# A change to a kernel

A Trainium2 kernel in raw Bass. Each change is traced through the code before it is run; then its result is given, and at the end why.

## The inputs

From the reference program:

~~~python
kernel_name = 'mk_xattn_seq_d2_seqx_r8_d16588'
_drawn_inputs = setup_inputs
def setup_inputs(seed: int=0):
    np.random.seed(seed)
    _w = jnp.asarray
    def _rec_inputs():
        import jax
        import jax.numpy as jnp
        _rk = jax.random.key(seed)
        x = -0.0002928 + 1 * jax.random.normal(jax.random.fold_in(_rk, 1), (8, 100, 128), jnp.float32)
        _lenS = 100 - jax.random.randint(jax.random.fold_in(_rk, 7), (8,), 0, max(1, 100 // 4) + 1, jnp.int32)
        _lenS2 = 1444 - jax.random.randint(jax.random.fold_in(_rk, 8), (8,), 0, max(1, 1444 // 4) + 1, jnp.int32)
        _ctx_1024P = jax.random.normal(jax.random.fold_in(_rk, 11), (8, 16, 128), jnp.float32)
        _ctx_1024c = jax.random.dirichlet(jax.random.fold_in(_rk, 511), 0.3 * jnp.ones((16,), jnp.float32), (8, 1444))
        _ctx_1024t = jnp.einsum('bsk,bkd->bsd', _ctx_1024c, _ctx_1024P)
        _ctx_1024t = _ctx_1024t * jax.lax.rsqrt(jnp.mean(jnp.square(_ctx_1024t)) + 1e-12) * 0.953939
        ctx_1024 = -1.39393e-06 + 0.999914 * (_ctx_1024t + 0.3 * jax.random.normal(jax.random.fold_in(_rk, 611), (8, 1444, 128), jnp.float32))
        return (x, ctx_1024)
    x, ctx_1024 = _rec_inputs()
    def _L0_xattn_setup():
        import jax, jax.numpy as jnp
        import numpy as np
        B, Q, KV = (2, 256, 256)
        D_MODEL = 128
        N_HEADS = 16
        D_KV = 64
        EPS = 1e-06
        key = jax.random.key(seed)
        ks = jax.random.split(key, 7)
        s = 0.02
        return {'hidden_states': jax.random.normal(ks[0], (B, Q, D_MODEL), jnp.float32), 'key_value_states': jax.random.normal(ks[1], (B, KV, D_MODEL), jnp.float32), 'wq': jax.random.normal(ks[2], (D_MODEL, N_HEADS * D_KV), jnp.float32) * s, 'wk': jax.random.normal(ks[3], (D_MODEL, N_HEADS * D_KV), jnp.float32) * s, 'wv': jax.random.normal(ks[4], (D_MODEL, N_HEADS * D_KV), jnp.float32) * s, 'wo': jax.random.normal(ks[5], (N_HEADS * D_KV, D_MODEL), jnp.float32) * s, 'norm_w': jnp.ones((D_MODEL,), jnp.float32)}
    _L0_xattn_all = _L0_xattn_setup()
    _L0_xattn_in = {k: v for k, v in _L0_xattn_all.items() if k in ('wq', 'wk', 'wv', 'wo', 'norm_w')}
    del _L0_xattn_all
    def _L1_xattn_setup():
        import jax, jax.numpy as jnp
        import numpy as np
        B, SR, SF, D = (8, 256, 256, 128)
        key = jax.random.key(seed)
        k1, k2 = jax.random.split(key)
        H_real = jax.random.normal(k1, (B, SR, D), dtype=jnp.float32)
        H_fake = jax.random.normal(k2, (B, SF, D), dtype=jnp.float32)
        return {'H_real': H_real, 'H_fake': H_fake}
    _L1_xattn_all = _L1_xattn_setup()
    _L1_xattn_in = {k: v for k, v in _L1_xattn_all.items() if k in ()}
    del _L1_xattn_all
    return {'x': x, 'ctx_1024': ctx_1024, 'L0_xattn_wq': _L0_xattn_in['wq'], 'L0_xattn_wk': _L0_xattn_in['wk'], 'L0_xattn_wv': _L0_xattn_in['wv'], 'L0_xattn_wo': _L0_xattn_in['wo'], 'L0_xattn_norm_w': _L0_xattn_in['norm_w']}
def setup_inputs(seed=0):
    import zlib
    import numpy as np
    out = dict(_drawn_inputs(seed))
    spreads = {'L0_xattn_norm_w': (1.0, 0.6)}
    factors = {'L0_xattn_wq': 2.854, 'L0_xattn_wk': 2.956}
    for name, (base, spread) in spreads.items():
        noise = np.random.default_rng([zlib.crc32(name.encode()), seed]).standard_normal(out[name].shape)
        drawn = base * np.exp(spread * noise) if base else spread * noise
        out[name] = jnp.asarray(drawn.astype(out[name].dtype))
    for name, factor in factors.items():
        out[name] = (out[name] * factor).astype(out[name].dtype)
    return out
~~~

## The kernel

This version passes the check below. Parts that the changes do not touch are left out, as marked.

~~~python
from contextlib import ExitStack
import concourse.bass as bass
from concourse import mybir
F32 = mybir.dt.float32
F32R = mybir.dt.float32r
ALU = mybir.AluOpType
ACT = mybir.ActivationFunctionType
AX = mybir.AxisListType
EPS = 1e-6
DH = 64
P = 128
QD = 32
def bass_two_cross_attentions(nc, x, ctx_in, wq, wk, wv, wo, norm_w, out):
    B, Q, D = x.shape
    S = ctx_in.shape[1]
    H = wq.shape[1] // DH
    HP = H // 2
    R = H * Q
    FULL = S // P
    TAIL = S - FULL * P
    TW = TAIL + 1
    MAIN = FULL * P
# ... lines 23 to 29 left out
    ODD = ITEMS.index(LATE) // 2
    CHUNKS = [(0, 512), (512, 512), (1024, S - 1024)]
    NC = len(CHUNKS)
    TURN_SLOTS = [(0, 4), (4, 4), (8, 3)]
    DMA_LAG, HI_LAG, LO_LAG, PV_LAG = 3, 5, 5, 7
    ACT_MOVES = [(3, 2), (3, 3)]
    TOTAL = STEPS * B + 2 * ODD + PV_LAG + 2
    LAST_LATE = STEPS * B + ITEMS.index(LATE)
# ... lines 38 to 48 left out
    for step in range(STEPS * (B + 1)):
        UPTO.append((UPTO[-1] if UPTO else 0) + (item_at(step) is not None))
    def upto(step):
        return 0 if step < 0 else UPTO[min(step, len(UPTO) - 1)]
    GROUPS = [(b, g) for b in range(B + 1) for g in range(NG)
              if item_at(STEPS * b + 2 * g) is not None or item_at(STEPS * b + 2 * g + 1) is not None]
# ... lines 55 to 57 left out
    def number(group):
        return GROUPS.index(group)
    def tiles(group, piece):
        b, g = group
        there = [t for t in range(2) if item_at(STEPS * b + 2 * g + t) is not None
# ... lines 63 to 67 left out
    def landed_value(group, piece):
        same = [k for k in GROUPS if number(k) % 2 == number(group) % 2 and k <= group and tiles(k, piece)]
        return 16 * 8 * len(same)
    UNITS = []
    for b, g in GROUPS:
        if g != ODD:
            UNITS.append(("pair", b, g))
# ... lines 75 to 79 left out
    def unit_no(unit):
        return UNITS.index(unit) + 1
    def last_unit_no(group):
        b, g = group
        if g != ODD:
            return unit_no(("pair", b, g))
        return unit_no(("last", b, g)) if b < B else unit_no(("late", b - 1, g))
    def product_at(step):
        group, half = group_at(step, PV_LAG)
        if group is None:
            return None
        b, g = group
        if g != ODD:
            return ("pair", b, g), half, 2
        unit = ("late", b - 1, g) if half == 0 else ("last", b, g)
        return (unit, 0, 1) if unit in UNITS else None
    def finished_at(step):
        had = product_at(step - 1)
        return had[0] if had is not None and had[1] == had[2] - 1 else None
    OUT_HEADS = {(4, "B"): range(0, 4), (5, "B"): range(4, 8), (6, "B"): range(8, 12), (7, "A"): range(12, 16)}
    OUT_STEP = 7
    ROW_STEP = 8
# ... lines 102 to 107 stand in the diff
    LO_STEPS = [5, 6]
    CTX0_LO_STEPS = [1, 2]
    STACK_STEP = 4
    LOAD_STEP = 7
    STORE_STEP = 5
# ... lines 113 to 120 stand in the diff
        elif (s, place) in EVEN_PAIRS and b < B:
            yield "pair", b, EVEN_PAIRS[s, place]
        if (s, place) == (FIN_STEP, "A") and b >= 2:
            yield "final", b - 2, 0
        if (s, place) == (OUT_STEP, "A") and 1 <= b <= B:
            yield "out", b - 1, 0
        if (s, place) == (ROW_STEP, "A") and 1 <= b <= B:
            yield "rows", b - 1, 0
        if s in CTX_STEPS and place == "A" and b + 1 < B:
            yield "ctx", b + 1, CTX_STEPS.index(s)
    USES = [use for step in range(TOTAL) for place in "AB" for use in bank_uses(step, place)]
    def use_no(use):
        return USES.index(use) + 1
    HI_USES = [use for use in USES if use[0] in ("pair", "ctx")]
    def hi_no(use):
        return HI_USES.index(use) + 1
    def head_cols(h):
        at = (h % 2) * HP + h // 2
        return slice(P * at, P * (at + 1))
    with ExitStack() as stack:
        def sb(name, shape, dt=F32):
            return stack.enter_context(nc.sbuf_tensor(name, shape, dt))
        def sem(name):
            return stack.enter_context(nc.semaphore(name))
        ident = sb("ident", [P, P])
        lo_rows = sb("lo_rows", [P, 1])
        hi_rows = sb("hi_rows", [P, 1])
        norm_col = sb("norm_col", [P, 1])
        x_T = sb("x_T", [P, B * Q])
        xn_T = sb("xn_T", [P, B * Q])
        wqk = sb("wqk", [P, H * D])
        wvo = sb("wvo", [P, H * D])
        q_hi = sb("q_hi", [P, 2, R], F32R)
        q_lo = sb("q_lo", [P, 2, R], F32R)
# ... lines 155 to 176 left out
        with ExitStack() as early:
            def staged(name, shape):
                return early.enter_context(nc.sbuf_tensor(name, shape, F32))
            wq_sb = staged("wq_sb", [P, H * DH])
            wk_sb = staged("wk_sb", [P, H * DH])
            x_sq = staged("x_sq", [P, B, D])
            wqT = staged("wqT", [P, HP * D])
            wkT = staged("wkT", [P, HP * D])
            x_rows = staged("x_rows", [P, B, D])
            xn_rows = staged("xn_rows", [P, B, D])
            stats = staged("stats", [P, 7, B])
            staged("gap", [P, H * D - 7 * B])
            wv_sb = staged("wv_sb", [P, H * DH])
            wo_sb = staged("wo_sb", [P, HP, D])
            wvT = staged("wvT", [P, HP * D])
# ... lines 192 to 195 left out
            return LO_REGIONS[number(group) % 3]
        def hi_region(group):
            return HI_REGIONS[number(group) % 2]
        def ps(name, banks):
            return stack.enter_context(nc.psum_tensor(name, [P, banks, 512], F32))
# ... lines 201 to 212 stand in the diff
        wvo_loaded = sem("wvo_loaded")
        norm_loaded = sem("norm_loaded")
        ctx_loaded = sem("ctx_loaded")
        consts_begun = sem("consts_begun")
        consts_ready = sem("consts_ready")
        ident_begun = sem("ident_begun")
        ident_ready = sem("ident_ready")
        x_squared = sem("x_squared")
        x_meansq = sem("x_meansq")
        x_root = sem("x_root")
        x_newton = sem("x_newton")
        xn_ready = sem("xn_ready")
# ... lines 225 to 240 stand in the diff
        pair0_made = sem("pair0_made")
        pair0_hi = sem("pair0_hi")
        pair0_lo = sem("pair0_lo")
        scored = sem("scored")
        maxed = sem("maxed")
# ... lines 246 to 262 left out
        bank_read = sem("bank_read")
# ... lines 264 to 274 left out
        def of_pair(q, j):
            return q[:, :, 2 * Q * j:2 * Q * (j + 1)].rearrange("p a (h q) -> p h a q", h=2)
        def in_bank(bank):
            return bank[:, 0:4 * Q].rearrange("p (h a q) -> p h a q", h=2, a=2)
# ... lines 279 to 281 left out
        def ps_main(bank, c):
            return bank[:, 0:P * TURN_SLOTS[c][1]].rearrange("p (j b i) -> p j b i", b=4, i=QD)
        def cT_tail(cT):
            return cT[:, MAIN:S]
        def ps_tail(bank):
            return bank[:, P * TURN_SLOTS[NC - 1][1]:P * TURN_SLOTS[NC - 1][1] + TAIL]
        def score_tile(step, m):
            at = NC * (step % 2)
            return ps_s[0:m, at:at + NC, :].rearrange("p b n -> p (b n)")[:, 0:S]
        def move(group, a, k):
            t0, nt = tiles(group, a // 2)
            src = blocks[QD * a:QD * (a + 1), number(group) % 2, k, t0:t0 + nt, :, :]
            dst = turned_p[QD * k:QD * (k + 1), lo_region(group), 2 * a + t0:2 * a + t0 + nt, :, :]
            return dst.rearrange("p t s j -> p (t s j)").bitcast(F32), src.rearrange("p t s j -> p (t s j)")
# ... lines 296 to 301 left out
        def _(sp):
            def load_ctx(b):
                main = ctx_in[b:b + 1, 0:MAIN, :].rearrange("a (p j) d -> p (a j) d", j=FULL)
                sp.dma_start(ctx_raw[:, 0:FULL, :], main).then_inc(ctx_loaded, 16)
                for k in range(3):
                    sp.dma_start(ctx_raw[k * TW:k * TW + TAIL, FULL, :], ctx_in[b, MAIN:S, :])\
                        .then_inc(ctx_loaded, 16)
            sp.dma_start(x_rows[0:Q, :, :], x.rearrange("b q d -> q b d")).then_inc(x_loaded, 16)
            for i in range(2):
                half = slice(512 * i, 512 * (i + 1))
                sp.dma_start(wq_sb[:, half], wq[:, half]).then_inc(wq_loaded[i], 16)
                sp.dma_start(wk_sb[:, half], wk[:, half]).then_inc(wk_loaded[i], 16)
                if i == 0:
                    sp.dma_start(norm_col[:, :], norm_w.rearrange("(d a) -> d a", a=1)).then_inc(norm_loaded, 16)
                    sp.wait_ge(consts_begun, 1)
                    load_ctx(0)
            sp.dma_start(wv_sb[:, :], wv).then_inc(wvo_loaded, 16)
            sp.dma_start(wo_sb[:, :, :], wo.rearrange("(g e) d -> e g d", e=P)).then_inc(wvo_loaded, 16)
            def spread(group):
                b, g = group
                n = number(group)
                sp.wait_ge(block_turned, 2 * upto(STEPS * b + 2 * g + 1))
# ... lines 324 to 333 stand in the diff
                            sp.dma_start(*move(group, a, k)).then_inc(landed[a // 2][n % 2], 16)
            for step in range(TOTAL):
                b, s = divmod(step, STEPS)
                group, half = group_at(step, DMA_LAG)
                if group is not None and half == 0:
                    spread(group)
                if s == LOAD_STEP and b + 1 < B:
                    if b:
                        sp.wait_ge(bank_made, use_no(("ctx", b, NC - 1)))
                    else:
                        sp.wait_ge(ctx0_turned, NC)
                    sp.wait_ge(c_lo_done, 2 * (b + 1))
                    sp.wait_ge(stack_steps, 3 * (b + 1))
                    load_ctx(b + 1)
                if s == STORE_STEP and b >= 2:
                    sp.wait_ge(bank_read, use_no(("final", b - 2, 0)))
                    sp.dma_start(out[b - 2, :, :], result[0:Q, :]).then_inc(stored, 16)
            sp.wait_ge(bank_read, use_no(("final", B - 1, 0)))
            sp.dma_start(out[B - 1, :, :], result[0:Q, :]).then_inc(stored, 16)
            sp.wait_ge(stored, 16 * B)
        @block.gpsimd
        def _(pool):
            pool.memset(ident[:, :], 0.0).then_inc(ident_begun, 1)
            pool.wait_ge(ident_begun, 1)
            pool.affine_select(out=ident[:, :], in_=ident[:, :], compare_op=ALU.not_equal, fill=1.0,
# ... lines 359 to 382 left out
            def stack_tail(b):
                raw = ctx_raw[:, FULL, :]
                dst = c_hi[b % 2][:, FULL, :]
                pool.tensor_copy(tail_a[:, :].bitcast(F32R), raw).then_inc(stack_steps, 1)
                pool.wait_ge(stack_steps, 3 * b + 1)
                pool.tensor_tensor(dst, raw, tail_a[:, :], ALU.subtract).then_inc(stack_steps, 1)
# ... lines 389 to 391 left out
                pool.tensor_scalar(dst, dst.bitcast(F32), lo_rows[:, 0:1], None, ALU.mult)\
                    .then_inc(tail_masked, 1)
                pool.wait_ge(tail_masked, 2 * (b + 1))
                pool.tensor_tensor(dst, tail_a[:, :], dst.bitcast(F32), ALU.add)\
# ... lines 396 to 398 left out
            def split_tail(step):
                item = item_at(step)
                if item is None:
# ... lines 402 to 404 left out
                src = probs[step % 2][0:m, MAIN:S + 1]
                pool.wait_ge(inverted, k)
                for c in range(2):
                    pool.tensor_copy(t[0:m, c * TW:(c + 1) * TW].bitcast(F32R), src).then_inc(tail_hi, 1)
                pool.wait_ge(tail_hi, 2 * k)
                pool.tensor_tensor(t[0:m, 2 * TW:3 * TW].bitcast(F32R), src, t[0:m, 0:TW],
                                   ALU.subtract).then_inc(tail_split, 1)
            def take_remainder(group, piece):
                if group is None or tiles(group, piece) is None:
# ... lines 414 to 423 left out
            for step in range(TOTAL):
                b, s = divmod(step, STEPS)
                split_tail(step - 1)
                if step in CTX0_LO_STEPS:
                    ctx_lo(0, CTX0_LO_STEPS.index(step))
                if s in LO_STEPS and 1 <= b < B:
                    ctx_lo(b, LO_STEPS.index(s))
# ... lines 431 to 436 left out
                if s == ROW_STEP and 1 <= b < B:
                    pool.wait_ge(bank_read, use_no(("out", b - 1, 0)))
                    pool.tensor_copy(x1_hi[:, :], x1_T[:, :]).then_inc(x1_hi_done, 1)
                    pool.wait_ge(x1_hi_done, b)
                    pool.tensor_tensor(x1_lo[:, :], x1_T[:, :], x1_hi[:, :].bitcast(F32),
# ... lines 442 to 453 stand in the diff
                act.activation(wqk[:, 512 * i:512 * (i + 1)], bank, ACT.Copy,
# ... lines 455 to 484 stand in the diff
                    what, bb, k = use
                    if what == "pair":
                        act.wait_ge(bank_made, use_no(use))
                        act.activation(of_pair(q_hi, k), in_bank(ps_m[:, 0]), ACT.Copy).then_inc(bank_hi, 1)
                    elif what == "ctx":
                        act.wait_ge(bank_made, use_no(use))
                        t = act.activation(cT_main(cT_hi[bb % 2], k), ps_main(ps_m[:, 0], k), ACT.Copy)
                        if k == NC - 1:
                            t = act.activation(cT_tail(cT_hi[bb % 2]), ps_tail(ps_m[:, 0]), ACT.Copy)
                        t.then_inc(bank_hi, 1)
            def exponential(step):
                item = item_at(step)
                if item is None:
# ... lines 498 to 504 left out
            def spread_one(group, half):
                if group is None or tiles(group, 1) is None:
                    return
                b, g = group
                n = number(group)
                if half == 0:
                    act.wait_ge(block_turned, 2 * upto(STEPS * b + 2 * g + 1))
# ... lines 512 to 518 stand in the diff
                    return
                n = number(group)
                act.wait_ge(landed[piece][n % 2], landed_value(group, piece))
                if n >= 2:
                    act.wait_ge(product, last_unit_no(GROUPS[n - 2]))
                act.activation(of_piece(hi_region(group), group, piece, RUN),
                               of_piece(lo_region(group), group, piece, RUN).bitcast(F32), ACT.Copy)\
                    .then_inc(rounded, 1)
            def round_ctx(b, part):
                j0, j1 = SPLIT_SLOTS[part]
                act.activation(c_hi[b % 2][:, j0:j1, :], ctx_raw[:, j0:j1, :], ACT.Copy).then_inc(c_hi_done, 1)
            def copy_part(unit):
                first, w = {"pair": (2 * P, 2 * P), "late": (P, Q), "last": (2 * QD, 4 * QD)}[unit[0]]
                act.wait_ge(product, unit_no(unit))
# ... lines 533 to 555 stand in the diff
                    if s == SPLIT_STEPS[0]:
                        act.wait_ge(ctx_loaded, 64 * (b + 1))
# ... lines 558 to 571 stand in the diff
            dve.tensor_tensor(x_sq[0:Q, :, :], x_rows[0:Q, :, :], x_rows[0:Q, :, :], ALU.mult)\
                .then_inc(x_squared, 1)
            dve.wait_ge(x_squared, 1)
            dve.tensor_reduce(stats[0:Q, 0, :], x_sq[0:Q, :, :], AX.X, ALU.add).then_inc(x_meansq, 1)
            dve.wait_ge(x_meansq, 1)
# ... lines 577 to 590 left out
            dve.tensor_tensor(stats[0:Q, 5, :], stats[0:Q, 4, :], stats[0:Q, 3, :], ALU.mult)\
                .then_inc(x_newton, 1)
            dve.wait_ge(x_newton, 5)
            for i in range(B):
                dve.tensor_scalar(xn_rows[0:Q, i, :], x_rows[0:Q, i, :], stats[0:Q, 5, i:i + 1], None,
# ... lines 596 to 609 stand in the diff
                    if what == "pair":
                        dve.wait_ge(bank_hi, hi_no(use))
                        lo_part(of_pair(q_lo, k), in_bank(ps_m[:, 0]), of_pair(q_hi, k)).then_inc(bank_read, 1)
                    elif what == "ctx":
                        dve.wait_ge(bank_hi, hi_no(use))
                        hi, lo = cT_hi[bb % 2], cT_lo[bb % 2]
                        t = lo_part(cT_main(lo, k), ps_main(ps_m[:, 0], k), cT_main(hi, k))
                        if k == NC - 1:
                            t = lo_part(cT_tail(lo), ps_tail(ps_m[:, 0]), cT_tail(hi))
# ... lines 619 to 625 stand in the diff
                            dve.wait_ge(x1_hi_done, B)
                            lo_part(x1_lo[:, :], x1_T[:, :], x1_hi[:, :]).then_inc(x1_split, 1)
                    elif what == "rows":
                        dve.wait_ge(bank_made, use_no(use))
                        dve.tensor_copy(x1_rows[0:Q, :], ps_m[0:Q, 0, 0:D]).then_inc(bank_read, 1)
                    elif what == "final":
                        dve.wait_ge(bank_made, use_no(use))
                        dve.wait_ge(late_inverted, bb + 1)
                        if bb:
                            dve.wait_ge(stored, 16 * bb)
                            dve.wait_ge(bank_read, use_no(("rows", bb, 0)))
                        dve.scalar_tensor_tensor(out=result[0:Q, :], in0=ps_m[0:Q, 0, 0:D],
                                                 scalar=late_rinv[0:Q, 0:1],
                                                 in1=x1_rows[0:Q, :], op0=ALU.mult, op1=ALU.add)\
                            .then_inc(bank_read, 1)
            def take_out(unit):
                what, b, g = unit
                dve_count = unit_no(unit)
                if what == "late":
                    dve.wait_ge(product_part, dve_count)
                    dve.tensor_tensor(late_T[:, :], ps_o[:, 0, 0:Q], o_part[:, 0:Q], ALU.add)\
                        .then_inc(product_out, 1)
                    return
                if g == 0 and b:
                    dve.wait_ge(bank_made, use_no(("out", b - 1, 0)))
                if what == "pair":
                    dve.wait_ge(product_part, dve_count)
                    r0 = P * ITEMS[2 * g]
                    a_by_t = [v.rearrange("p (a t j) -> p a t j", a=4, t=2)
                              for v in (ps_o[:, 0, 0:2 * P], o_part[:, :])]
                    dve.tensor_tensor(o_norm[:, r0:r0 + 2 * P].rearrange("p (t a j) -> p a t j", a=4, t=2), *a_by_t,
                                      ALU.mult).then_inc(o_normed, 1)
                else:
                    dve.wait_ge(product_part, dve_count)
                    w = 2 * QD
                    dve.tensor_tensor(o_part[:, 0:w], ps_o[:, 0, 0:w], o_part[:, 0:w], ALU.add)\
# ... lines 662 to 665 left out
            def maximum(step):
                item = item_at(step)
                if item is None:
# ... lines 669 to 673 left out
            def turn_blocks(step):
                item = item_at(step)
                if item is None:
# ... lines 677 to 681 left out
                dst = blocks[0:m, n % 2, :, t, :, :].rearrange("p k s j -> p k (s j)")
                if n >= 2:
                    for piece in range(2):
                        if tiles(GROUPS[n - 2], piece) is not None:
                            dve.wait_ge(landed[piece][n % 2], landed_value(GROUPS[n - 2], piece))
                dve.wait_ge(exped, upto(step))
                dve.transpose(dst[:, :, 0:FULL * QD],
# ... lines 689 to 691 left out
                dve.transpose(dst[:, :, FULL * QD:RUN], tails[step % 2][0:m, :].rearrange("p (k n) -> p k n", k=4))\
                    .then_inc(block_turned, 1)
            def invert(step):
                item = item_at(step)
                if item is None:
# ... lines 697 to 702 left out
            for step in range(TOTAL):
# ... lines 704 to 707 left out
                read_bank(step, "A")
                if step:
                    turn_blocks(step - 1)
                unit = finished_at(step + 1)
                if unit is not None:
                    take_out(unit)
                read_bank(step, "B")
# ... lines 715 to 755 stand in the diff
                    t = pe.transpose(dst[:, P * (j - j0):P * (j - j0 + 1)], ctx_raw[:, j, :], ident[:, :])
                if c == NC - 1:
# ... lines 758 to 771 stand in the diff
                    return
                b, s = divmod(step, STEPS)
                m = rows(item)
                need(pe, exped, upto(step - 2))
                if item == LATE:
                    pe.wait_ge(x1_hi_done, b)
                    pe.wait_ge(x1_split, b)
                    a_hi, a_lo = x1_hi[:, :], x1_lo[:, :]
# ... lines 780 to 795 stand in the diff
                    dst = ps_s[0:m, NC * (step % 2) + c, 0:w]
                    pe.matmul(dst, a_hi, cT_hi[cp][:, c0:c0 + w], start=True, stop=False)
                    pe.matmul(dst, a_hi, cT_lo[cp][:, c0:c0 + w], start=False, stop=False)
                    t = pe.matmul(dst, a_lo, cT_hi[cp][:, c0:c0 + w], start=False, stop=True)
                t.then_inc(scored, 1)
            def bank_free(use):
                need(pe, bank_read, use_no(use) - 1)
            def write_bank(step, place):
                b, s = divmod(step, STEPS)
                for use in bank_uses(step, place):
# ... lines 806 to 813 stand in the diff
                        if k == 0:
                            pe.wait_ge(ctx_loaded, 64 * (bb + 1))
                        turn_ctx(ps_m[:, 0], k).then_inc(bank_made, 1)
                    elif what == "rows":
                        bank_free(use)
                        pe.transpose(ps_m[0:Q, 0, 0:D], x1_T[:, :], ident[:, :]).then_inc(bank_made, 1)
                    elif what == "final":
                        bank_free(use)
                        pe.wait_ge(product_out, unit_no(("late", bb, ODD)) - normed_before(("late", bb, ODD)))
                        pe.transpose(ps_m[0:Q, 0, 0:D], late_T[:, :], ident[:, :]).then_inc(bank_made, 1)
                heads = OUT_HEADS.get((s, place))
                if heads and 1 <= b <= B:
                    use = ("out", b - 1, 0)
                    if heads[0] == 0:
                        bank_free(use)
                    pe.wait_ge(o_normed, NG * b if heads[-1] == H - 1 else NG * (b - 1) + NG - 2)
                    for h in heads:
                        t = pe.matmul(ps_m[:, 0, 0:Q], wvo[:, head_cols(h)], o_norm[:, Q * h:Q * (h + 1)],
                                      start=(h == 0), stop=(h == H - 1))
                    if heads[-1] == H - 1:
                        t.then_inc(bank_made, 1)
            def normed_before(unit):
                return len([u for u in UNITS[:unit_no(unit)] if u[0] != "late"])
# ... lines 837 to 843 stand in the diff
                if had[0] == "late":
                    pe.wait_ge(product_out, unit_no(had) - normed_before(had))
                else:
                    pe.wait_ge(o_normed, normed_before(had))
            def products(step):
                had = product_at(step)
                if had is None:
                    return
                unit, part, parts = had
                what, bb, g = unit
                group = (bb + 1, g) if what == "late" else (bb, g)
                cp = bb % 2
                lo, hi = lo_region(group), hi_region(group)
                todo = []
                if what == "pair":
                    dst = ps_o[:, 0, 0:2 * P]
                    for j in range(FULL):
                        todo += [(dst, c_hi[cp][:, j, :], turned_p[:, hi, :, j, :]),
                                 (dst, c_lo[cp][:, j, :], turned_p[:, hi, :, j, :]),
                                 (dst, c_hi[cp][:, j, :], turned_p[:, lo, :, j, :])]
                    todo.append((dst, c_hi[cp][:, FULL, :], turned_p[:, hi, :, FULL, :]))
                    rinv = (ps_o[:, 0, 2 * P:4 * P], rinv_ones[:, :], turned_p[:, hi, :, FULL, :])
                else:
                    t, nq = (0, 4) if what == "late" else (1, 2)
                    w = QD * nq
                    both = ps_o[:, 0, 0:2 * w]
                    own = ps_o[:, 0, 0:w] if hi < lo else ps_o[:, 0, w:2 * w]
                    at, by = min(hi, lo), abs(hi - lo)
                    for j in range(FULL):
                        todo += [(both, c_hi[cp][:, j, :], turned_p[:, at:at + by + 1:by, t:t + 2 * nq:2, j, :]),
                                 (own, c_lo[cp][:, j, :], turned_p[:, hi, t:t + 2 * nq:2, j, :])]
                    todo.append((own, c_hi[cp][:, FULL, :], turned_p[:, hi, t:t + 2 * nq:2, FULL, :]))
                    rinv = (ps_o[:, 0, 2 * w:3 * w], rinv_ones[:, :], turned_p[:, hi, t:t + 2 * nq:2, FULL, :])
                cut = [len(todo) * k // parts for k in range(parts + 1)]
                if part == 0:
                    pe.wait_ge(remainder, pieces_to(group))
                    out_waits(unit)
                    if g == 0:
                        pe.wait_ge(c_lo_done, 2 * (bb + 1))
                        pe.wait_ge(stack_steps, 3 * (bb + 1))
                    if what != "late":
                        pe.matmul(*rinv, start=True, stop=True)
                for i in range(cut[part], cut[part + 1]):
                    t = pe.matmul(*todo[i], start=(i == 0), stop=(i == len(todo) - 1))
                if part == parts - 1:
# ... lines 889 to 926 stand in the diff
    import numpy as _np
    import concourse.bacc as _bacc
    from concourse import mybir as _mybir
    from concourse.bass_utils import run_bass_kernel_spmd as _run
    nc = _bacc.Bacc("TRN2", target_bir_lowering=False, num_devices=1)
# ... lines 932 to 936 left out
    for i, (shape, dtype) in enumerate(_OUTS):
# ... lines 938 to 942 left out
~~~

## The check

Each version is built for the chip and then run in the instruction-level simulator with its race detector on. The run must end, and the outputs must be finite and agree with the reference within bounds. A version can fail by a data race, a semaphore race, a deadlock, NaN or inf, wrong values, a read of memory that it has not written, or a refusal by the build. The simulator fills memory that was never written with NaN and refuses most reads of bytes that still belong to an earlier tile.

## Change 1, to the kernel above

~~~diff
--- before.py
+++ after.py
@@ -102,6 +102,7 @@
     FIN_STEP = 4
     CTX_STEPS = [11, 12, 13]
     ODD_PAIRS = {(2, "A"): 0, (3, "A"): 1, (8, "B"): 2, (9, "A"): 3, (10, "A"): 4, (10, "B"): 5}
+    FIRST_PAIRS = {1: 2, 2: 3, 5: 4, 6: 5, 8: 6, 10: 7}
     EVEN_PAIRS = {(0, "A"): 6, (1, "A"): 7}
     SPLIT_STEPS = [4, 5]
     SPLIT_SLOTS = [(0, 6), (6, 11)]
@@ -113,8 +114,8 @@
     def bank_uses(step, place):
         b, s = divmod(step, STEPS)
         if b == 0:
-            if place == "A" and s < HP - 1:
-                yield "pair", 0, s + 1
+            if place == "A" and s in FIRST_PAIRS:
+                yield "pair", 0, FIRST_PAIRS[s]
         elif b % 2 == 1:
             if (s, place) in ODD_PAIRS and b + 1 < B:
                 yield "pair", b + 1, ODD_PAIRS[s, place]
@@ -201,12 +202,16 @@
         ps_s = ps("ps_s", 6)
         ps_o = ps("ps_o", 1)
         ps_m = ps("ps_m", 1)
-        WQK_BANKS = [(0, ps_s[:, 0]), (2, ps_s[:, 2]), (1, ps_o[:, 0]), (3, ps_s[:, 4])]
-        PAIR0_BANK = ps_s[:, 0]
+        WQK_BANKS = [(0, ps_s[:, 0]), (2, ps_s[:, 2])]
         CTX0_BANKS = [ps_s[:, 4], ps_s[:, 5], ps_s[:, 3]]
+        PAIR0_BANKS = [ps_m[:, 0], ps_o[:, 0]]
         WEIGHT_BANKS = [ps_s[:, 4], ps_s[:, 5]]
-        WVT_STEPS = {1: 0, 2: 1}
-        WVO_STEPS = {3: 0, 4: 1, 5: 2, 6: 3}
+        EARLY = [(1, "A", "wqT", 1, ps_o), (1, "B", "wkT", 1, ps_o), (2, "A", "wqk", 1, ps_o), (2, "B", "wqk", 3, ps_o),
+                 (3, "A", "xn", 1, ps_o), (3, "A", "x", 0, ps_m), (3, "B", "wvT", 0, ps_o),
+                 (4, "A", "wvT", 1, ps_o), (4, "A", "x", 1, ps_m), (4, "B", "wvo", 0, ps_o),
+                 (5, "A", "wvo", 2, ps_o), (5, "B", "wvo", 1, ps_o), (6, "A", "wvo", 3, ps_o)]
+        def early_no(what, i):
+            return [use[2:4] for use in EARLY].index((what, i)) + 1
         x_loaded = sem("x_loaded")
         wq_loaded = [sem(f"wq_loaded{i}") for i in range(2)]
         wk_loaded = [sem(f"wk_loaded{i}") for i in range(2)]
@@ -225,16 +230,12 @@
         wT_turned = sem("wT_turned")
         wqT_copied = sem("wqT_copied")
         wkT_copied = sem("wkT_copied")
+        early_made = sem("early_made")
+        early_read = sem("early_read")
         wqk_made = sem("wqk_made")
         wqk_ready = sem("wqk_ready")
         xn_turned = sem("xn_turned")
-        x_turned = sem("x_turned")
-        xT_copied = sem("xT_copied")
         xnT_copied = sem("xnT_copied")
-        wvT_turned = sem("wvT_turned")
-        wvT_copied = sem("wvT_copied")
-        wvo_made = sem("wvo_made")
-        wvo_ready = sem("wvo_ready")
         ctx0_turned = sem("ctx0_turned")
         ctx0_hi = sem("ctx0_hi")
         ctx0_lo = sem("ctx0_lo")
@@ -324,10 +325,11 @@
                 if n >= 3:
                     sp.wait_ge(product, last_unit_no(GROUPS[n - 3]))
                 elif n == 2:
-                    sp.wait_ge(wvo_ready, 4)
+                    sp.wait_ge(early_read, len(EARLY))
+                elif n == 1:
+                    sp.wait_ge(early_read, early_no("x", 1))
                 elif n == 0:
-                    sp.wait_ge(wqk_ready, 4)
-                    sp.wait_ge(xT_copied, 2)
+                    sp.wait_ge(early_made, early_no("wkT", 1))
                 for a in range(4):
                     for k in range(4):
                         if tiles(group, a // 2) is not None and (a, k) not in ACT_MOVES:
@@ -442,12 +444,6 @@
                                        ALU.subtract).then_inc(x1_split, 1)
         @block.scalar
         def _(act):
-            def copy_wqT(half):
-                act.wait_ge(wT_turned, 2 * half + 1)
-                act.activation(wqT[:, 512 * half:512 * (half + 1)], WEIGHT_BANKS[0], ACT.Copy).then_inc(wqT_copied, 1)
-            def copy_wkT(half):
-                act.wait_ge(wT_turned, 2 * half + 2)
-                act.activation(wkT[:, 512 * half:512 * (half + 1)], WEIGHT_BANKS[1], ACT.Copy).then_inc(wkT_copied, 1)
             def copy_wqk(k):
                 i, bank = WQK_BANKS[k]
                 act.wait_ge(wqk_made, k + 1)
@@ -455,30 +451,48 @@
                                scale=norm_col[:, 0:1]).then_inc(wqk_ready, 1)
             act.wait_ge(consts_begun, 3)
             act.activation(stats[0:Q, 6, :], tails[0][0:Q, 0:B], ACT.Sqrt)
-            copy_wqT(0)
+            act.wait_ge(wT_turned, 1)
+            act.activation(wqT[:, 0:512], WEIGHT_BANKS[0], ACT.Copy).then_inc(wqT_copied, 1)
             act.wait_ge(x_meansq, 2)
             act.activation(stats[0:Q, 2, :], stats[0:Q, 1, :], ACT.Sqrt).then_inc(x_root, 1)
-            copy_wkT(0)
+            act.wait_ge(wT_turned, 2)
+            act.activation(wkT[:, 0:512], WEIGHT_BANKS[1], ACT.Copy).then_inc(wkT_copied, 1)
             act.wait_ge(x_root, 1)
             act.activation(stats[0:Q, 6, :], stats[0:Q, 2, :], ACT.Exp)
             act.wait_ge(norm_loaded, 16)
-            for i in range(2):
-                copy_wqk(i)
-                act.wait_ge(xn_turned, i + 1)
-                act.activation(xn_T[:, 400 * i:400 * (i + 1)], (ps_o, ps_m)[i][:, 0, 0:400], ACT.Copy)\
-                    .then_inc(xnT_copied, 1)
-            for c in range(NC):
+            for k in range(2):
+                copy_wqk(k)
+            act.wait_ge(xn_turned, 1)
+            act.activation(xn_T[:, 0:4 * Q], ps_o[:, 0, 0:4 * Q], ACT.Copy).then_inc(xnT_copied, 1)
+            def round_ctx0(c):
                 act.wait_ge(ctx0_turned, c + 1)
                 t = act.activation(cT_main(cT_hi[0], c), ps_main(CTX0_BANKS[c], c), ACT.Copy)
                 if c == NC - 1:
                     t = act.activation(cT_tail(cT_hi[0]), ps_tail(CTX0_BANKS[c]), ACT.Copy)
                 t.then_inc(ctx0_hi, 1)
-            act.wait_ge(pair0_made, 1)
-            act.activation(of_pair(q_hi, 0), in_bank(PAIR0_BANK), ACT.Copy).then_inc(pair0_hi, 1)
-            for i in range(2):
-                act.wait_ge(x_turned, i + 1)
-                act.activation(x_T[:, 400 * i:400 * (i + 1)], (ps_o, ps_m)[i][:, 0, 0:400], ACT.Copy)\
-                    .then_inc(xT_copied, 1)
+            def round_pair0(j):
+                act.wait_ge(pair0_made, j + 1)
+                act.activation(of_pair(q_hi, j), in_bank(PAIR0_BANKS[j]), ACT.Copy).then_inc(pair0_hi, 1)
+            round_ctx0(0)
+            round_ctx0(1)
+            round_pair0(0)
+            round_ctx0(2)
+            round_pair0(1)
+            def copy_early(step, place):
+                for use in EARLY:
+                    if use[0:2] != (step, place):
+                        continue
+                    what, i, bank = use[2:]
+                    act.wait_ge(early_made, early_no(what, i))
+                    if what == "wqk":
+                        t = act.activation(wqk[:, 512 * i:512 * (i + 1)], bank[:, 0], ACT.Copy, scale=norm_col[:, 0:1])
+                    elif what in ("xn", "x"):
+                        dst = xn_T if what == "xn" else x_T
+                        t = act.activation(dst[:, 4 * Q * i:4 * Q * (i + 1)], bank[:, 0, 0:4 * Q], ACT.Copy)
+                    else:
+                        dst = {"wqT": wqT, "wkT": wkT, "wvT": wvT, "wvo": wvo}[what]
+                        t = act.activation(dst[:, 512 * i:512 * (i + 1)], bank[:, 0], ACT.Copy)
+                    t.then_inc(early_read, 1)
             def round_bank(step, place):
                 b, s = divmod(step, STEPS)
                 for use in bank_uses(step, place):
@@ -512,7 +526,11 @@
                     if n >= 3:
                         act.wait_ge(product, last_unit_no(GROUPS[n - 3]))
                     elif n == 2:
-                        act.wait_ge(wvo_ready, 4)
+                        act.wait_ge(early_read, len(EARLY))
+                    elif n == 1:
+                        act.wait_ge(early_read, early_no("x", 1))
+                    elif n == 0:
+                        act.wait_ge(early_made, early_no("wkT", 1))
                 act.dma_start(*move(group, *ACT_MOVES[half])).then_inc(landed[1][n % 2], 16)
             def round_piece(group, piece):
                 if group is None or tiles(group, piece) is None:
@@ -533,23 +551,19 @@
                 act.activation(o_part[:, 0:w], ps_o[:, 0, first:first + w], ACT.Copy).then_inc(product_part, 1)
             for step in range(TOTAL):
                 b, s = divmod(step, STEPS)
-                if step == 0:
-                    copy_wqT(1)
-                    copy_wkT(1)
                 if s == OUT_STEP and b == B:
                     act.wait_ge(bank_read, use_no(("out", B - 1, 0)))
                     act.activation(x1_hi[:, :], x1_T[:, :], ACT.Copy).then_inc(x1_hi_done, 1)
                 round_piece(*group_at(step, HI_LAG))
                 round_bank(step, "A")
+                copy_early(step, "A")
                 spread_one(*group_at(step, DMA_LAG))
                 exponential(step)
                 unit = finished_at(step + 1)
                 if unit is not None:
                     copy_part(unit)
                 round_bank(step, "B")
-                if step == 0:
-                    copy_wqk(2)
-                    copy_wqk(3)
+                copy_early(step, "B")
                 if step < 2:
                     round_ctx(0, step)
                 if s in SPLIT_STEPS and 1 <= b < B:
@@ -558,14 +572,6 @@
                         if b >= 2:
                             act.wait_ge(product, unit_no(("late", b - 2, ODD)))
                     round_ctx(b, SPLIT_STEPS.index(s))
-                if step in WVT_STEPS:
-                    i = WVT_STEPS[step]
-                    act.wait_ge(wvT_turned, i + 1)
-                    act.activation(wvT[:, 512 * i:512 * (i + 1)], ps_o[:, 0], ACT.Copy).then_inc(wvT_copied, 1)
-                if step in WVO_STEPS:
-                    i = WVO_STEPS[step]
-                    act.wait_ge(wvo_made, i + 1)
-                    act.activation(wvo[:, 512 * i:512 * (i + 1)], ps_o[:, 0], ACT.Copy).then_inc(wvo_ready, 1)
         @block.vector
         def _(dve):
             dve.wait_ge(x_loaded, 16)
@@ -596,14 +602,20 @@
                                   ALU.mult).then_inc(xn_ready, 1)
             def lo_part(dst, src, hi):
                 return dve.tensor_tensor(dst, src, hi.bitcast(F32), ALU.subtract)
-            for c in range(NC):
+            def ctx0_remainder(c):
                 dve.wait_ge(ctx0_hi, c + 1)
                 t = lo_part(cT_main(cT_lo[0], c), ps_main(CTX0_BANKS[c], c), cT_main(cT_hi[0], c))
                 if c == NC - 1:
                     t = lo_part(cT_tail(cT_lo[0]), ps_tail(CTX0_BANKS[c]), cT_tail(cT_hi[0]))
                 t.then_inc(ctx0_lo, 1)
-            dve.wait_ge(pair0_hi, 1)
-            lo_part(of_pair(q_lo, 0), in_bank(PAIR0_BANK), of_pair(q_hi, 0)).then_inc(pair0_lo, 1)
+            def pair0_remainder(j):
+                dve.wait_ge(pair0_hi, j + 1)
+                lo_part(of_pair(q_lo, j), in_bank(PAIR0_BANKS[j]), of_pair(q_hi, j)).then_inc(pair0_lo, 1)
+            ctx0_remainder(0)
+            ctx0_remainder(1)
+            pair0_remainder(0)
+            ctx0_remainder(2)
+            pair0_remainder(1)
             def read_bank(step, place):
                 for use in bank_uses(step, place):
                     what, bb, k = use
@@ -619,7 +631,7 @@
                         t.then_inc(bank_read, 1)
                     elif what == "out":
                         dve.wait_ge(bank_made, use_no(use))
-                        dve.wait_ge(xT_copied, 2)
+                        dve.wait_ge(early_read, early_no("x", 1))
                         dve.tensor_tensor(x1_T[:, :], ps_m[:, 0, 0:Q], x_T[:, bb * Q:(bb + 1) * Q],
                                           ALU.add).then_inc(bank_read, 1)
                         if bb == B - 1:
@@ -715,41 +727,38 @@
         @block.tensor
         def _(pe):
             pe.wait_ge(ident_ready, 1)
-            def turn_weights(half):
-                for i, (src, loaded) in enumerate(((wq_sb, wq_loaded), (wk_sb, wk_loaded))):
-                    pe.wait_ge(loaded[half], 16)
-                    if half == 1:
-                        pe.wait_ge(ctx0_lo, i + 1)
-                    for j in range(4):
-                        g = 4 * half + j
-                        t = pe.transpose(WEIGHT_BANKS[i][:, P * j:P * (j + 1)], src[:, P * g:P * (g + 1)], ident[:, :])
-                    t.then_inc(wT_turned, 1)
-            def make_wqk(k):
-                i, bank = WQK_BANKS[k]
-                pe.wait_ge(wqT_copied, i % 2 + 1)
-                pe.wait_ge(wkT_copied, i % 2 + 1)
+            def turn_weights(dst, src, half, done):
+                for j in range(4):
+                    g = 4 * half + j
+                    t = pe.transpose(dst[:, P * j:P * (j + 1)], src[:, P * g:P * (g + 1)], ident[:, :])
+                t.then_inc(done, 1)
+            def make_wqk(i, bank, done):
                 for j in range(4):
                     h = 2 * (4 * (i % 2) + j) + i // 2
                     at = slice(DH * (h % 2), DH * (h % 2) + DH)
                     blk = slice(P * (h // 2), P * (h // 2) + P)
                     t = pe.matmul(bank[:, P * j:P * (j + 1)], wqT[at, blk], wkT[at, blk],
                                   start=True, stop=True)
-                t.then_inc(wqk_made, 1)
-            def turn_x(src, half, done):
+                t.then_inc(done, 1)
+            def turn_x(src, half, dst, done):
                 for j in range(4):
-                    t = pe.transpose((ps_o, ps_m)[half][:, 0, Q * j:Q * (j + 1)], src[0:Q, 4 * half + j, :],
-                                     ident[0:Q, 0:Q])
+                    t = pe.transpose(dst[:, Q * j:Q * (j + 1)], src[0:Q, 4 * half + j, :], ident[0:Q, 0:Q])
                 t.then_inc(done, 1)
             def make_pair(even, j, bank):
                 for i in range(2):
                     t = pe.matmul(bank[:, 2 * Q * i:2 * Q * (i + 1)], wqk[:, head_cols(2 * j + i)],
                                   xn_T[:, Q * even:Q * (even + 2)], start=True, stop=True)
                 return t
-            turn_weights(0)
-            for half in range(2):
-                make_wqk(half)
-                pe.wait_ge(xn_ready, 4 * (half + 1))
-                turn_x(xn_rows, half, xn_turned)
+            pe.wait_ge(wq_loaded[0], 16)
+            turn_weights(WEIGHT_BANKS[0], wq_sb, 0, wT_turned)
+            pe.wait_ge(wk_loaded[0], 16)
+            turn_weights(WEIGHT_BANKS[1], wk_sb, 0, wT_turned)
+            pe.wait_ge(wqT_copied, 1)
+            pe.wait_ge(wkT_copied, 1)
+            for i, bank in WQK_BANKS:
+                make_wqk(i, bank, wqk_made)
+            pe.wait_ge(xn_ready, 4)
+            turn_x(xn_rows, 0, ps_o[:, 0], xn_turned)
             def turn_ctx(dst, c):
                 j0, nj = TURN_SLOTS[c]
                 for j in range(j0, j0 + nj):
@@ -758,14 +767,49 @@
                     t = pe.transpose(ps_tail(dst), ctx_raw[0:TAIL, FULL, :], ident[0:TAIL, 0:TAIL])
                 return t
             pe.wait_ge(ctx_loaded, 64)
-            for c in range(NC):
+            for c in range(2):
                 turn_ctx(CTX0_BANKS[c], c).then_inc(ctx0_turned, 1)
             pe.wait_ge(wqk_ready, 2)
             pe.wait_ge(xnT_copied, 1)
-            make_pair(0, 0, PAIR0_BANK).then_inc(pair0_made, 1)
-            for half in range(2):
-                pe.wait_ge(xnT_copied, half + 1)
-                turn_x(x_rows, half, x_turned)
+            make_pair(0, 0, PAIR0_BANKS[0]).then_inc(pair0_made, 1)
+            turn_ctx(CTX0_BANKS[2], 2).then_inc(ctx0_turned, 1)
+            make_pair(0, 1, PAIR0_BANKS[1]).then_inc(pair0_made, 1)
+            def early(step, place):
+                for n, use in enumerate(EARLY):
+                    if use[0:2] != (step, place):
+                        continue
+                    what, i, bank = use[2:]
+                    same = [k for k in range(n) if EARLY[k][4] is bank]
+                    if same:
+                        pe.wait_ge(early_read, same[-1] + 1)
+                    elif bank is ps_o:
+                        pe.wait_ge(pair0_lo, 2)
+                    else:
+                        pe.wait_ge(bank_read, use_no(("pair", 0, 3)))
+                    if what == "wqT":
+                        pe.wait_ge(wq_loaded[i], 16)
+                        turn_weights(bank[:, 0], wq_sb, i, early_made)
+                    elif what == "wkT":
+                        pe.wait_ge(wk_loaded[i], 16)
+                        turn_weights(bank[:, 0], wk_sb, i, early_made)
+                    elif what == "wvT":
+                        pe.wait_ge(wvo_loaded, 32)
+                        turn_weights(bank[:, 0], wv_sb, i, early_made)
+                    elif what == "wqk":
+                        make_wqk(i, bank[:, 0], early_made)
+                    elif what == "xn":
+                        pe.wait_ge(xn_ready, B)
+                        turn_x(xn_rows, i, bank[:, 0], early_made)
+                    elif what == "x":
+                        turn_x(x_rows, i, bank[:, 0], early_made)
+                    elif what == "wvo":
+                        pe.wait_ge(early_read, early_no("wvT", 1))
+                        for j in range(4):
+                            h = 2 * (4 * (i % 2) + j) + i // 2
+                            at = slice(DH * (h % 2), DH * (h % 2) + DH)
+                            t = pe.matmul(bank[:, 0, P * j:P * (j + 1)], wvT[at, P * (h // 2):P * (h // 2) + P],
+                                          wo_sb[at, h // 2, :], start=True, stop=True)
+                        t.then_inc(early_made, 1)
             def scores(step):
                 item = item_at(step)
                 if item is None:
@@ -780,16 +824,14 @@
                     cp = (b - 1) % 2
                 else:
                     even, pair = b - b % 2, -(-(P * item + m) // (2 * Q)) - 1
-                    if (even, pair) == (0, 0):
-                        pe.wait_ge(pair0_lo, 1)
+                    if even == 0 and pair < 2:
+                        pe.wait_ge(pair0_lo, pair + 1)
                     else:
                         pe.wait_ge(bank_read, use_no(("pair", even, pair)))
                     a_hi, a_lo = [q[:, b % 2, P * item:P * item + m] for q in (q_hi, q_lo)]
                     cp = b % 2
                     if s == 0 and b:
                         pe.wait_ge(bank_read, use_no(("ctx", b, NC - 1)))
-                if step == 1:
-                    pe.wait_ge(wqk_ready, 4)
                 for c, (c0, w) in enumerate(CHUNKS):
                     if step == 0:
                         pe.wait_ge(ctx0_lo, c + 1)
@@ -806,8 +848,10 @@
                     what, bb, k = use
                     if what == "pair":
                         bank_free(use)
-                        if bb == 0 and k >= 4:
-                            pe.wait_ge(wqk_ready, 4)
+                        if bb == 0 and k == 2:
+                            pe.wait_ge(pair0_lo, 1)
+                        if bb == 0 and k == 4:
+                            pe.wait_ge(early_read, early_no("x", 1))
                         make_pair(bb, k, ps_m[:, 0]).then_inc(bank_made, 1)
                     elif what == "ctx":
                         bank_free(use)
@@ -837,7 +881,7 @@
             def out_waits(unit):
                 i = UNITS.index(unit)
                 if i == 0:
-                    pe.wait_ge(wvo_ready, 4)
+                    pe.wait_ge(early_read, len(EARLY))
                     pe.wait_ge(ones_ready, 1)
                     return
                 had = UNITS[i - 1]
@@ -889,38 +933,11 @@
                     t.then_inc(product, 1)
             for step in range(TOTAL):
                 scores(step)
-                if step == 0:
-                    turn_weights(1)
-                    pe.wait_ge(xT_copied, 2)
                 write_bank(step, "A")
-                if step == 0:
-                    make_wqk(2)
-                    make_wqk(3)
+                early(step, "A")
                 products(step)
                 write_bank(step, "B")
-                if step in WVT_STEPS:
-                    i = WVT_STEPS[step]
-                    if i == 0:
-                        pe.wait_ge(wvo_loaded, 32)
-                        pe.wait_ge(wqk_ready, 4)
-                    else:
-                        pe.wait_ge(wvT_copied, 1)
-                    for j in range(4):
-                        g = 4 * i + j
-                        t = pe.transpose(ps_o[:, 0, P * j:P * (j + 1)], wv_sb[:, P * g:P * (g + 1)], ident[:, :])
-                    t.then_inc(wvT_turned, 1)
-                if step in WVO_STEPS:
-                    i = WVO_STEPS[step]
-                    if i == 0:
-                        pe.wait_ge(wvT_copied, 2)
-                    else:
-                        pe.wait_ge(wvo_ready, i)
-                    for j in range(4):
-                        h = 2 * (4 * (i % 2) + j) + i // 2
-                        at = slice(DH * (h % 2), DH * (h % 2) + DH)
-                        t = pe.matmul(ps_o[:, 0, P * j:P * (j + 1)], wvT[at, P * (h // 2):P * (h // 2) + P],
-                                      wo_sb[at, h // 2, :], start=True, stop=True)
-                    t.then_inc(wvo_made, 1)
+                early(step, "B")
 _INS = ['x', 'ctx_1024', 'L0_xattn_wq', 'L0_xattn_wk', 'L0_xattn_wv', 'L0_xattn_wo', 'L0_xattn_norm_w']
 _OUTS = [((8, 100, 128), 'float32')]
 def kernel(**inputs):
~~~

### Trace

1. Hunks in diff order.
   - `FIRST_PAIRS` added; `bank_uses` for b == 0 yields pairs 2..7 at steps 1, 2, 5, 6, 8, 10 in `ps_m`. Pair 1 leaves `USES`.
   - `WQK_BANKS` cut to two; `PAIR0_BANKS` = `ps_m`, `ps_o`; an `EARLY` list of 13 uses of `ps_o`/`ps_m`; `early_no`.
   - Semaphores `early_made`, `early_read` replace the x, wvT and wvo ones.
   - SP `spread`: new waits for n = 0, 1, 2.
   - ACT: straight-line start, `round_ctx0`, `round_pair0`, `copy_early`; `spread_one` waits; step loop.
   - DVE: reordered ctx0 and pair0 remainders; the "out" wait.
   - PE: helpers take a bank and a semaphore; new start; `early`; waits in `scores`, `write_bank`, `out_waits`; step loop.

2. Shapes: Q=100, H=16, HP=8, R=1600, FULL=11, TAIL=36. `EARLY` numbers: wqT1=1, wkT1=2, wqk1=3, wqk3=4, xn1=5, x0=6, wvT0=7, wvT1=8, x1=9, wvo0=10, wvo2=11, wvo1=12, wvo3=13. Only PE increments `early_made` and only ACT increments `early_read`, both in this order. The Trainium skill, on TensorE, says matmuls complete in program order, and calls the ScalarE queue strict FIFO. So each count names one event.

3. PE start. Weights half 0 go to `ps_s` banks 4 and 5. The waits `wqT_copied` 1 and `wkT_copied` 1 precede both `make_wqk` and the later ctx0 chunks into the same banks 4 and 5. The wqk products use banks 0 and 2; xn half 0 uses `ps_o`. Pair 0 goes to unused `ps_m` after `wqk_ready` 2 and `xnT_copied` 1; pair 1 goes to `ps_o`, whose xn columns are already copied by that same wait. Is the order across engines acyclic? PE: ctx 0, ctx 1, pair 0, ctx 2, pair 1. ACT and DVE take them in exactly that order. It closes.

4. Are the wqk blocks for the first pairs there? `h = 2*(4*(i%2)+j)+i//2`: i=0 gives heads 0,2,4,6 and i=2 gives 1,3,5,7, stored at 4i+j as `head_cols` reads them. Pairs 0..3 use heads 0..7, so i=0 and 2 suffice. Pairs 4..7 need i=1 and 3; pair 4 waits `early_read` 9, beyond 4. `xn_T` columns 0:200 suffice for even=0 and 200:400 for even=2; from even=4 the half copied at count 5 is needed, and 9 was already waited for.

5. Are pairs made before scores read them? `pair = ceil((128*item+m)/200)-1`. Items 0..9 need 0,1,1,2,3,3,4,5,5,6; items 10, 11, 12 need 7. `scores(step)` precedes `write_bank(step, "A")`.
   - Step 3 needs pair 2, made at 1; step 4 needs 3, made at 2; step 6 needs 4, made at 5; step 7 needs 5, made at 6; step 9 needs 6, made at 8.
   - Pair 7 is made at step 10. Would item 10 stand at step 10? The `ITEMS` line is left out. Late products run 7 steps after the score slot, and `FIN_STEP = 4` of the following batch uses `late_T`; with 14 steps a late slot at 10 gives product step 17, i.e. step 3, just before 4. A slot at 12 would give step 5, too late for `final`. So slot 10 fits as LATE, absent for b = 0, and item 12 at step 11 finds pair 7 made.
   - Pairs 0 and 1 are guarded by `pair0_lo` 1 or 2; b=1 has even=0 too and takes the same branch. No printed read asks `use_no` for them.

6. `ps_m` occupancy. Pair 2 waits `pair0_lo` 1 (DVE is the last reader of pair 0). Pair 3 waits `bank_read` 1. x0 waits `bank_read` of ("pair",0,3), which is 2; x1 waits `early_read` 6; pair 4 at step 5 waits `early_read` 9. Pair 5 waits `bank_read` 3. No two-engine overlap in the bank remains.

7. `ps_o` occupancy. wqT1 waits `pair0_lo` 2. Then each waits for its predecessor: wkT1 1, wqk1 2, wqk3 3, xn1 4, wvT0 5, wvT1 7, wvo0 8, wvo2 10, wvo1 11, wvo3 12. The first product at step 7 waits `early_read` 13. Data: wqk1 needs both half-1 transposes copied, count 2; the wvo products need wvT halves at 7 and 8, and the wait is 8. Every read has its writer.

8. Does the interleave deadlock? ACT copies in "A" after `round_bank` and in "B" after `exponential(step)`.
   - PE (1,B) wants count 1, given by ACT (1,A) before its exponential. PE (2,A) wants 2, given after exponential(1), whose scores are issued already.
   - PE (3,A) wants 4, after exponential(2); x0 also wants DVE's pair 3 remainder, issued at DVE step 2.
   - PE (4,A) wants 7, after exponential(3); PE (5,A) wants 10, from ACT (4,B); PE (6,A) wants 12, from ACT (5,B).
   - ACT at step 5 first runs `round_piece` on group 0, waiting for SP's moves; those need `block_turned` from the first two items and `early_made` 2, both old by then. No cycle.

9. SBUF overlay, the riskiest weakening: n = 0 used to wait for all wqk and x_T work. One `turned_p` region is 8*12*32 = 3072 floats. The staged order in floats: wq_sb, wk_sb, x_sq fill 0..3072; wqT, wkT, x_rows fill 3072..6144; xn_rows, stats (56) and gap (1992) fill 6144..9216; wv_sb, wo_sb, wvT fill 9216..12288. Regions match exactly if `turned_p` starts there, but `LO_REGIONS`, `HI_REGIONS` and the allocation of `turned_p` are in left-out lines.
   - n = 0 over the first block: wq_sb and wk_sb have their last reads at wqT1 and wkT1, both done by `early_made` 2. Closed for that region.
   - n = 1 over the second: `early_read` 9 follows wqk3 (last read of wqT/wkT) and x1 (last of x_rows).
   - n = 2 over the wv block: count 13, after all wvo matmuls.
   - The hi region of group 0 is written by ACT at step 5. If it holds xn_rows and stats, ACT has already waited for `early_made` 5 at (3,A), and `xn_ready` 8 stands behind that. Closed by ACT's own order.
   If `LO_REGIONS[0]` were the second block, wqT would be overwritten too soon; the three graded waits match blocks one, two and four, so the printed lines do not support that.

10. ACT's own moves: group 0 at step 3 waits `early_made` 2, group 1 at step 5 waits 9, satisfied by (4,A); group 2 at step 7 waits 13, satisfied by (6,A). The `half == 0` guard precedes both of ACT's transfers.

11. Score banks. Step 0 writes `ps_s` 0..2 after `wqk_ready` 2 and `ctx0_lo` c+1; step 1 writes 3..5, after `ctx0_lo` 3. Removing the `step == 1` wait on `wqk_ready` 4 leaves no reader, since bank 4 no longer holds a wqk product.

12. Values: wqk copies keep `scale=norm_col[:, 0:1]`, with `norm_loaded` waited earlier; wvT and wvo are copied unscaled; x copies use 4Q*i. DVE's "out" waits count 9, both halves of `x_T`. No printed line uses a removed semaphore.

13. Weighing: no fault follows from any step. The riskiest new access is group 0's spread into the region of wq_sb/wk_sb/x_sq, closed by `sp.wait_ge(early_made, early_no("wkT", 1))`, given the layout of step 9. The remaining doubt is the unseen region order and item order. The forecast is that it passes.

Verdict before the run: it passes the check (chance of passing: 85 in 100).

### Result

The version failed with a data race.

~~~text
RaceCondition: Single-core race (core 0)
READ(cT_hi0) without proper synchronization with prior op WRITE(cT_hi0) which is Activation instruction #12, but this READ is only synchronized with Activation instructions through #11.
Prior Instruction I-2016 : ACT Activation wait:S[ctx0_turned]>=3 out=[dt.float32r@cT_hi0_set+256:[[1444, 128], [32, 3], [352, 4], [1, 32]]] in=[dt.float32@ps_s_set+1536:[[3072, 128], [1, 384]], 0, 1, 0] func=ActivationFunctionType.Copy 
Current Instruction I-4752 :  PE Matmult wait:S[ctx0_lo]>=1 out=[dt.float32@ps_s_set:[[3072, 128], [1, 512]]] in=[dt.float32r@cT_hi0_set:[[1444, 128], [1, 512]], dt.float32r@q_hi_set:[[3200, 128], [1, 128]]] start_tensor_calc=True stop_tensor_calc=False tile_size=(128, 128) tile_position=(0, 0) 
~~~

## Trying a fix

The message names a write of `cT_hi0` at column 256 in runs `[32, 3], [352, 4], [1, 32]`: columns 256 to 351 and the same 96 at each further 352, which are slots 8 to 10, chunk 2. The reader is the first score matmul, columns 0 to 511, under `ctx0_lo` >= 1. Chunks of `TURN_SLOTS` are thus interleaved through the row, while `CHUNKS` are contiguous, so every main score chunk needs all three. Counted from the code, ACT's #11 is `round_pair0(0)` and #12 is `round_ctx0(2)`. Formerly `pair0_lo` 1 followed all three ctx0 remainders in DVE's queue and hid the short wait `c + 1`; the reordering puts it after only two. The repair must wait for `NC` remainders before the first matmul, which covers `cT_hi` and `cT_lo` and keeps the new start order.

~~~diff
--- before.py
+++ after.py
@@ -835,5 +835,5 @@
                 for c, (c0, w) in enumerate(CHUNKS):
                     if step == 0:
-                        pe.wait_ge(ctx0_lo, c + 1)
+                        pe.wait_ge(ctx0_lo, NC)
                     dst = ps_s[0:m, NC * (step % 2) + c, 0:w]
                     pe.matmul(dst, a_hi, cT_hi[cp][:, c0:c0 + w], start=True, stop=False)
~~~

At step 0, `ctx0_lo` 3 follows DVE's last ctx0 remainder, which itself waited for `ctx0_hi` 3, so both halves of the row are complete. PE has already issued chunk 2 and both early pairs, so the longer wait closes no cycle, and step 1 inherits it. The remaining risk is a hidden fault in the new `EARLY` schedule or in the overlay regions, whose left-out order is only likely. Recounted waits there hold, so passing is favoured. Chance of passing: 88 in 100.

The patched version passed the check.

The run confirms that waiting for all three remainders closes the fault the check reported; the patched version was not run on a chip. It cures the fault, and all three turns have to be waited for, since each score chunk holds columns of all three. It is a little stricter than the try's "must wait for `NC` remainders before the first matmul" needs to be: that matmul reads only `cT_hi`, so `ctx0_hi` 3 would do for it, and only the second matmul, which reads `cT_lo`, needs all three remainders. It keeps the new start order. The repeats at c = 1 and 2 are redundant. DVE's queue order is another place to mend, not tried alone.

## Why change 1 failed

The waits before a read must together order it after every producer on another engine whose columns it covers, either by counting that producer's increment or through a later increment that is itself ordered after the producer. Here the producers go by context slot and the readers by column, and each block of 352 columns holds all eleven slots. Before the change, DVE ran all three context remainders ahead of the pair's, so `pair0_lo` 1 supplied the order. The Trainium skill says engines are ordered only through semaphores and that unsynced access to the same memory is a real hazard, so a chip could read stale columns as well.

The trace in hindsight. What step 3 states is true, but it stopped short. It compared the order "ctx 0, ctx 1, pair 0, ctx 2, pair 1" across engines only for a cycle and for bank reuse, then closed. It did not ask what `pair0_lo` 1 had implied before the move.

Step 11 used "after `ctx0_lo` c+1" for the score banks only. Neither it nor any other step asked whether that wait covers the `cT_hi` and `cT_lo` columns that step 0 reads. It would do so only if the columns of score chunk c had all been written by context turns 0 to c, which the matching widths of the turns and the score chunks, 512, 512 and 420, invite one to assume. Step 13 is therefore false: a fault was there, and the riskiest new access was step 0's context read, not group 0's spread.

Printed code argued against it: `ps_main` splits each bank into `p j b i` with `b=4, i=QD`, which suggests that the columns do not stay in slot order. `turn_blocks` also files each run as four blocks k of `FULL * QD` = 352 columns. With 352-column blocks, chunk 0 contains all eleven slots of block 0. Comparing the reads in `scores` with the writes in `round_ctx0` on that layout would have shown the short wait, although the lines of `cT_main` itself are left out.

The bank and early-count arithmetic in steps 2, 6 and 7 holds on recount.

To carry over. When a change reorders increments inside one engine's queue, list each wait elsewhere that relied on the old order, and recompute which columns the guarded read covers against those each producer writes, rather than matching chunk numbers.
